# A change to a kernel

A Trainium2 kernel in raw Bass. Each change is traced through the code before it is run; then its result is given, and at the end why.

## The inputs

From the reference program:

~~~python
kernel_name = 'mk_decoder_preln_d4_seqx_r8_1fc3be'
~~~

The reference program's inputs, by name, type and shape:

~~~text
x: float32 [4, 256, 256]
ctx_1024: float32 [4, 256, 128]
fside_BxS2xS2_0: float32 [4, 256, 256]
fside_BxSx2_0: float32 [4, 256, 2]
L0_attn_norm_w: float32 [256]
L0_attn_in_proj_w: float32 [6448, 256]
L0_attn_conv_w: float32 [3072, 4]
L0_attn_conv_b: float32 [3072]
L0_attn_dt_bias: float32 [48]
L0_attn_A_log: float32 [48]
L0_attn_D_param: float32 [48]
L0_attn_inner_norm_w: float32 [3072]
L0_attn_out_proj_w: float32 [256, 3072]
L0_attn_conv_state: float32 [1, 3072, 3]
L0_attn_ssm_state: float32 [1, 48, 128, 64]
L0_xattn_Wq: float32 [128, 128]
L0_xattn_bq: float32 [128]
L0_xattn_Wk: float32 [128, 128]
L0_xattn_bk: float32 [128]
L0_ffn_gate_w: float32 [256, 64]
L0_ffn_gate_proj: float32 [64, 256, 96]
L0_ffn_up_proj: float32 [64, 256, 96]
L0_ffn_down_proj: float32 [64, 96, 256]
L1_attn_Wq: float32 [256, 256]
L1_attn_bq: float32 [256]
L1_attn_Wk: float32 [256, 256]
L1_attn_bk: float32 [256]
L1_attn_Wv: float32 [256, 256]
L1_attn_bv: float32 [256]
L1_attn_Wo: float32 [256, 256]
L1_attn_bo: float32 [256]
L1_xattn_in_proj_w: float32 [256, 128]
L1_xattn_conv_w: float32 [256, 4]
L1_xattn_conv_b: float32 [256]
L1_xattn_x_proj_w: float32 [40, 256]
L1_xattn_dt_proj_w: float32 [256, 8]
L1_xattn_dt_proj_b: float32 [256]
L1_xattn_A_log: float32 [256, 16]
L1_xattn_D: float32 [256]
L1_ffn_weight: float32 [256, 256]
L1_ffn_bias: float32 [256]
L2_attn_Wq: float32 [256, 256]
L2_attn_Wk: float32 [64, 256]
L2_attn_Wv: float32 [64, 256]
L2_attn_Wo: float32 [256, 256]
L2_ffn_w_r: float32 [256]
L2_ffn_b_r: float32 []
L2_ffn_w1: float32 [256, 1024]
L2_ffn_b1: float32 [1024]
L2_ffn_w2: float32 [1024, 256]
L2_ffn_b2: float32 [256]
L3_attn_W_in: float32 [8224, 256]
L3_attn_W_out: float32 [256, 2048]
L3_attn_gamma: float32 [2048]
L3_attn_beta: float32 [2048]
L3_attn_D: float32 [32, 64]
L3_xattn_Wq: float32 [256, 256]
L3_xattn_Wkv: float32 [128, 512]
L3_xattn_Wout: float32 [256, 256]
L3_xattn_bout: float32 [256]
L3_ffn_wg: float32 [256, 8]
L3_ffn_w1: float32 [8, 128, 256]
L3_ffn_w2: float32 [8, 256, 128]
~~~

## The kernel

This version passes the check below. Parts that the changes do not touch are left out, as marked.

~~~python
from contextlib import ExitStack
import numpy as np
import concourse.bass as bass
from concourse import mybir
F32 = mybir.dt.float32
BF16 = mybir.dt.bfloat16
ALU = mybir.AluOpType
ACT = mybir.ActivationFunctionType
AX = mybir.AxisListType.X
P = 128
B = 4
S = 256
D = 256
KT = D // P
# ... lines 15 to 24 left out
SEM_CARRIED = 200
# ... lines 26 to 28 left out
class Stage:
    def __init__(self, nc, name):
        self.nc, self.name, self.stack, self.sems = nc, name, ExitStack(), []
    def __enter__(self):
        return self
    def sem(self, *names):
        new = [self.nc.alloc_semaphore(f"{self.name}_{n}", num=SEM_BASE + len(self.sems) + i)
               for i, n in enumerate(names)]
        self.sems += new
        return new if len(new) > 1 else new[0]
    def sbuf(self, name, shape, dtype=F32):
        return self.stack.enter_context(self.nc.sbuf_tensor(f"{self.name}_{name}", shape, dtype))
    def psum(self, name, shape, dtype=F32):
        return self.stack.enter_context(self.nc.psum_tensor(f"{self.name}_{name}", shape, dtype))
    def block(self):
        return self.nc.Block()
    def __exit__(self, *exc):
        if exc[0] is None:
            self.nc.all_engine_barrier(sems_to_clear=range(SEM_BASE, SEM_BASE + max(1, len(self.sems))))
            for s in self.sems:
# ... lines 49 to 64 left out
def normalize_rms(nc, g, loads, late, residual):
    res, xn, xT = g["res"], g["xn"], g["xT"]
    H = NT // 2
    with Stage(nc, f"ln{g['stage']}") as st:
# ... lines 69 to 78 left out
        with st.block() as block:
            @block.sync
            def _(sp):
                sp.dma_start(norm_w[:, :], g["in"]["norm_w"]).then_inc(loaded, 16)
                for to, of, sem in late[:2]:
# ... lines 84 to 86 left out
                for to, of, sem in late[2:]:
# ... lines 88 to 157 left out
def normalize(nc, g, loads=(), early=None, ones_in=(), mix=None, ahead=0, fill=(0, 0, 0)):
# ... lines 159 to 161 left out
    with Stage(nc, f"ln{g['stage']}") as st:
# ... lines 163 to 172 left out
        with st.block() as block:
# ... lines 174 to 269 left out
            def _(act):
# ... lines 271 to 278 left out
                for h in range(2):
                    act.wait_ge(rstd, h + 1)
                    act.wait_ge(shifted, h + 1)
                    for t in (h * H + 2, h * H + 3):
                        nc.scalar.activation(xn[:, t, :], res[:, t, :], ACT.Identity, bias=shift[:, t:t + 1],
# ... lines 284 to 323 left out
def mamba2(nc, g):
    I = g["in"]
    with Stage(nc, "l0w") as wst:
# ... lines 327 to 332 left out
        w_sems = [nc.alloc_semaphore(f"l0_w{c}", num=SEM_CHUNK + c) for c in range(len(L0_CHUNKS))]
        late = [(w_in[:, :, 2 * L0_I:], I["l0_w_in"][:, :, 2 * L0_I:], w_sems[0])]
        last_in = []
        for c, js in enumerate(L0_CHUNKS):
            for c0 in (L0_I, 0):
                cols = slice(c0 + js[0] * P, c0 + (js[-1] + 1) * P)
                (late if c < 2 else last_in).append((w_in[:, :, cols], I["l0_w_in"][:, :, cols], w_sems[c]))
        normalize_rms(nc, g, [(heads[:, :], I["l0_heads"]), (chan[:, :, :], I["l0_chan"]),
                              (g["identb"][:, :], I["identb"]), (g["maskT"][:, :], I["maskT"]),
                              (g["mask"][:, :], I["mask"])],
                      late, residual)
        mamba2_stream(nc, g, w_in, w_out, h0, chan, heads, w_sems, last_in, residual)
def mamba2_stream(nc, g, w_in, w_out, h0, chan, heads, w_sems, last_in, residual):
    res, xT, xn, ident, maskT = g["res"], g["xT"], g["xn"], g["ident"], g["maskT"]
    I = g["in"]
# ... lines 348 to 351 left out
    CU, RC = 2, 3
# ... lines 353 to 380 left out
    for n in range(FIRST, END):
        for kind, there in (("unit", has(n - 2)), ("element", p_pe(n))):
# ... lines 383 to 391 left out
    with Stage(nc, "l0") as st:
# ... lines 393 to 419 left out
        py = st.psum("py", [P, 512])
# ... lines 421 to 446 left out
        with st.block() as block:
            @block.sync
            def _(sp):
                sp.dma_start(h0[:, :], I["l0_h0"]).then_inc(h0_in, 16)
                for b in range(B):
# ... lines 452 to 456 left out
                    for c in range(NC):
# ... lines 458 to 461 left out
                        units = slice(2 * CU * c, 2 * CU * (c + 1))
                        sp.dma_start(cumR[:, at % RC, :, :],
                                     g["l0_rows"][b % 2, 0, None, units, :].broadcast_to([P, 2 * CU, S])
                                     ).then_inc(rows_in[at % RC], 16)
                        for e in range(2):
                            heads2 = g["l0_rows"][b % 2, 1, units, :].rearrange("(c e) t -> e c t", e=2)[e]
# ... lines 468 to 483 left out
            def _(pe):
# ... lines 485 to 492 left out
                for n in range(FIRST, END):
# ... lines 494 to 503 left out
                    if has(u):
                        b, j = divmod(u, L0_J)
                        pt_free(pt_at["unit", n])
# ... lines 507 to 616 left out
            def _(act):
                nc.scalar.activation(neg_a[:, :], heads[:, 1:2], ACT.Exp).then_inc(neg_exp, 1)
                for n in range(FIRST, END):
# ... lines 620 to 625 left out
                    if has(n):
# ... lines 627 to 631 left out
                        nc.scalar.activation(acc[:, n % RA, :], px[:, n % 2, 0:S], ACT.Identity,
                                             bias=chan[:, n % L0_J, 4:5], scale=chan[:, n % L0_J, 3:4]
                                             ).then_inc(ident_done, 1)
                    u = n - 1
                    if has(u):
# ... lines 637 to 639 left out
                        nc.scalar.activation(sg[:, u % 2, :], th[:, :], ACT.Identity, bias=1.0).then_inc(sg_done, 1)
                    u = n - 2
                    if has(u):
                        act.wait_ge(pt_written, pt_at["unit", n] + 1)
# ... lines 644 to 655 left out
                        for e in range(2):
                            head = 2 * j + e
                            row = cumR[:, slot, 2 * (u % CU) + e, :]
                            last = nc.scalar.activation(dec[:, u % 2, e, 0:S], row, ACT.Relu,
                                                        bias=cum[:, b % 2, 0, head:head + 1])
# ... lines 661 to 687 left out
                    if i is not None:
# ... lines 689 to 691 left out
                        for k in range(2):
                            last = nc.scalar.activation(qk[:, i % 2, k, :], pp[:, k * S:(k + 1) * S], ACT.Identity,
                                                        bias=mix_b[:, k:k + 1])
                        last.then_inc(qk_done, 1)
                    i = mix_at(n, 1)
                    if i is not None:
# ... lines 698 to 700 left out
                        for k in range(KT):
                            nc.scalar.activation(att[:, i % 2, k, :], pE[:, i % 2, k * S:(k + 1) * S], ACT.Exp,
                                                 bias=fac[:, i % 2, 0, k:k + 1],
# ... lines 704 to 713 left out
                    if b is not None:
                        if 3 in ks:
                            if b >= 1:
                                act.wait_ge(cum_done, b)
                            nc.scalar.activation(dt[:, 0, :], pt[0:L0_H, S:2 * S], ACT.Identity,
                                                 bias=heads[:, 0:1]).then_inc(pt_read, 1)
# ... lines 720 to 745 left out
                    if (b is not None and 6 in ks) or (bn is not None and kn == 6):
                        if n > FIRST:
                            nc.scalar.preload_act_table_set(EXP_LN)
                        if b is not None:
                            act.wait_ge(dt_act, 3 * b + 2)
                            nc.scalar.activation(dt[:, 3, :], dt[:, 2, :], ACT.Ln, bias=1.0).then_inc(dt_act, 1)
# ... lines 752 to 816 left out
            def _(dve):
# ... lines 818 to 832 left out
                for n in range(FIRST, END):
# ... lines 834 to 875 left out
                    if has(v):
                        dve.wait_ge(hc_done, v + 1)
                        dve.wait_ge(xf_done, v + 1)
                        dve.wait_ge(pt_written, pt_at["unit", v + 2] + 1)
# ... lines 880 to 939 left out
def turn_over(nc, out, identb, maskT, n):
    for _ in range(n):
        nc.tensor.matmul(out, identb[:, :], maskT[:, None, :].broadcast_to([P, out.shape[1], P]), start=True, stop=True)
# ... lines 943 to 946 left out
def mixture(nc, g):
    res, xT, I = g["res"], g["xT"], g["in"]
    TOK = B * S
    with Stage(nc, "moe") as wst:
# ... lines 951 to 956 left out
        loads = [nc.alloc_semaphore(f"moe_loaded{r}", num=SEM_MOE + r) for r in range(MOE_RING)]
        normalize(nc, g, [(gate[:, :, :], I["moe_gate"])])
        with Stage(nc, "moee") as st:
# ... lines 960 to 965 left out
            def pieces(e):
# ... lines 967 to 991 left out
            with st.block() as block:
# ... lines 993 to 1018 left out
                def _(pe):
# ... lines 1020 to 1025 left out
                    for i in range(U + LAG):
                        if i < U:
                            pe.wait_ge(cast, i + 1)
                            for n, (ps, read, done) in enumerate(((pg, g_read, g_done), (pu, u_read, u_done))):
# ... lines 1030 to 1037 left out
                        if i >= LAG:
                            pe.wait_ge(h_done, i - LAG + 1)
                            for e in experts(i - LAG):
                                for q in range(4):
# ... lines 1042 to 1045 left out
                                    for t in range(2 * q, 2 * q + 2):
                                        parts = pieces(e)
                                        for n, (j, rows) in enumerate(parts):
                                            last = nc.tensor.matmul(
                                                po[:, t, :], hb[rows, j % H, t * P:(t + 1) * P], db[rows, j % H, :],
                                                start=(n == 0), stop=(n == len(parts) - 1))
# ... lines 1052 to 1150 left out
                            dve.wait_ge(inv_done, j + 1)
                            nc.vector.tensor_tensor(gb[:, j % 4, :], gb[:, j % 4, :], ex[:, j % 4, :],
                                                    ALU.mult).then_inc(gated, 1)
                            dve.wait_ge(gated, j + 1)
                            dve.wait_ge(u_read, j + 1)
                            if j >= H:
                                dve.wait_ge(o_done, 4 * before(3 * ((j - H) // 3 + 1)))
                            nc.vector.tensor_tensor(hb[:, j % H, :], gb[:, j % 4, :], ub[:, j % 4, :],
                                                    ALU.mult).then_inc(h_done, 1)
                    for t in range(NT):
                        dve.wait_ge(rounded, t + 1)
                        nc.vector.tensor_tensor(res[:, t, :], res[:, t, :], accb[:, t, :], ALU.add)
TOK = B * S
HALF = TOK // 2
PIECES = 4
PAIRS = ((0, 0), (0, 1), (1, 0), (1, 1), (0, 2), (2, 0))
def head_parts(parts, H, HD):
    rows = min(P, H * HD)
    tiles = H * HD // rows
    flat = parts.rearrange("n w t -> n (w t)")[:, 0:H * HD * TOK]
    return flat.rearrange("n (b f w t) -> n b f w t", b=B, f=tiles, w=rows)
def load_rows(queue, stack, slot, parts, at, u, HD, done, part=slice(0, 1), of=1):
    n, f = stack.shape[2] // of, parts.shape[2] // of
    for c in range(len(PAIRS)):
        queue.dma_start(
# ... lines 1176 to 1183 stand in the diff
    heads, hd = vaug.shape[2], vaug.shape[3] - 1
    with Stage(nc, name) as st:
        qf = st.sbuf("qf", [P, 2, HALF])
        t1 = st.sbuf("t1", [P, HALF])
        rest = st.sbuf("rest", [P, HALF])
        parts = carried["pieces"]
        sent, first_in = carried["sent"], carried["first_in"]
        pm = st.psum("pm", [P, 2, 512])
        pw = st.psum("pw", [P, 2, 512])
        pv = st.psum("pv", [P, 2, 512])
        proj, taken, qf_done, split_done, v_chain, v_proj, v_done = st.sem(
            "proj", "taken", "qf_done", "split_done", "v_chain", "v_proj", "v_done")
        rotated, first_done = st.sem("rotated", "first_done")
        cleared, tables_in = st.sem("cleared", "tables_in")
        def srcs(src, k, cols):
            return src[:, k, cols] if src.shape[1] > 1 else src[:, 0, cols]
        with st.block() as block:
            @block.tensor
            def _(pe):
                for u in steps:
                    if u < len(units):
                        (w, ws, bias, tables, src, out), half = units[u]
                        cols = slice(half * HALF, (half + 1) * HALF)
                        if u >= 2:
                            pe.wait_ge(taken, u - 1)
                        for weight, ps in ((w, pm), (ws, pw)):
                            if weight is None:
                                continue
                            kts = weight.shape[1]
                            for k in range(kts):
                                last = nc.tensor.matmul(ps[0:weight.shape[2], u % 2, :], weight[:, k, :],
                                                        srcs(src, k, cols), start=(k == 0), stop=(k == kts - 1))
                        last.then_inc(proj, 1)
                    if u < NT:
                        if u >= 2:
                            pe.wait_ge(v_done, u - 1)
                        kts = vw.shape[1]
# ... lines 1221 to 1225 left out
            def _(act):
                slots = [(stack, n) for n in range(stacks[0].shape[1]) for stack in stacks]
                def clear(stack, n):
                    flat = stack[:, n, :, :].rearrange("p h t -> p (h t)").bitcast(F32)
                    nc.scalar.activation(flat, g["ones"][:, 0:1].broadcast_to([P, flat.shape[1]]), ACT.Copy,
                                         scale=0.0).then_inc(cleared, 1)
                clear(*slots[0])
                clear(*slots[1])
                for u in steps:
                    if u < len(units):
                        (w, ws, bias, tables, src, out), half = units[u]
                        width = w.shape[2]
                        if rotary:
                            act.wait_ge(rotated, u + 1)
                            if u >= PIECES:
                                act.wait_ge(sent[u % PIECES], 32 * (u // PIECES))
                            nc.scalar.copy(parts[0:width, u % PIECES, 0, :], qf[0:width, u % 2, :]).then_inc(first_done, 1)
                        else:
                            act.wait_ge(proj, u + 1)
                            if u >= 2:
                                act.wait_ge(split_done, u - 1)
                            nc.scalar.activation(qf[0:width, u % 2, :], pm[0:width, u % 2, :], ACT.Identity,
                                                 bias=0.0 if bias is None else bias).then_inc(taken, 1)
                    if u < NT and vb is None:
                        act.wait_ge(v_proj, u + 1)
                        nc.scalar.copy(vaug[:, u, :, 0:hd], pv[:, u % 2, 0:heads * hd].rearrange(
                            "p (h d) -> p h d", d=hd)).then_inc(v_done, 1)
                    if u + 2 < len(slots):
                        clear(*slots[u + 2])
            @block.gpsimd
            def _(pool):
                nc.gpsimd.memset(vaug[:, :, :, hd:hd + 1], 1.0)
# ... lines 1258 to 1269 stand in the diff
                def add_v(t):
                    dve.wait_ge(v_proj, t + 1)
                    nc.vector.tensor_tensor(
                        vaug[:, t, :, 0:hd], pv[:, t % 2, 0:heads * hd].rearrange("p (h d) -> p h d", d=hd),
                        vb.rearrange("p (h d) -> p h d", d=hd), ALU.add).then_inc(v_done, 1)
                if tables_of:
                    dve.wait_ge(tables_in, 16 * len(tables_of))
                def table(a, width, half):
                    if a.shape[1] == S:
                        return a[0:width, None, :].broadcast_to([width, HALF // S, S])
                    return a[0:width, half * HALF:(half + 1) * HALF].rearrange("p (b s) -> p b s", s=S)
                def by_s(a):
                    return a.rearrange("p (b s) -> p b s", s=S)
                def rotate(u):
                    (w, ws, bias, tables, src, out), half = units[u]
                    width = w.shape[2]
                    now = qf[0:width, u % 2, :]
                    dve.wait_ge(proj, u + 1)
                    if u >= 1:
                        dve.wait_ge(rotated, u)
                    link(nc.vector.tensor_tensor(by_s(t1[0:width, :]), by_s(pm[0:width, u % 2, :]),
                                                 table(tables[0], width, half), ALU.mult))
                    nc.vector.tensor_tensor(by_s(now), by_s(pw[0:width, u % 2, :]),
                                            table(tables[1], width, half), ALU.mult).then_inc(taken, 1)
                    dve.wait_ge(taken, u + 1)
                    nc.vector.tensor_tensor(now, now, t1[0:width, :], ALU.add).then_inc(rotated, 1)
                def split(u):
                    (w, ws, bias, tables, src, out), half = units[u]
                    width = w.shape[2]
                    now = qf[0:width, u % 2, :]
                    r, part = rest[0:width, :], [parts[0:width, u % PIECES, n, :] for n in range(3)]
                    if rotary:
                        dve.wait_ge(first_done, u + 1)
                    else:
                        dve.wait_ge(taken, u + 1)
                    if u >= 1:
                        dve.wait_ge(split_done, u)
                    if u >= PIECES:
                        dve.wait_ge(sent[u % PIECES], 32 * (u // PIECES))
                    if not rotary:
                        nc.vector.tensor_copy(part[0], now).then_inc(first_done, 1)
                        dve.wait_ge(first_done, u + 1)
                    link(nc.vector.tensor_tensor(r, now, part[0], ALU.subtract))
                    link(nc.vector.tensor_copy(part[1], r))
                    nc.vector.tensor_tensor(part[2], r, part[1], ALU.subtract).then_inc(split_done, 1)
                for u in range(len(units) + rotary):
                    if rotary and u < len(units):
                        rotate(u)
                    if u >= rotary:
                        split(u - rotary)
                    if vb is not None and u < NT:
                        add_v(u)
                if vb is not None:
                    for t in range(len(units), NT):
                        add_v(t)
            @block.sync
# ... lines 1326 to 1343 stand in the diff
def attend(nc, g, name, H, HD, NKV, causal, scale, qparts, kparts, stacks, vaug, w_out, b_out, carried):
    res, ident, identb = g["res"], g["ident"], g["identb"]
    qs, ks = stacks
    RING = qs.shape[1]
    KR = 96
    REP = H // NKV
    NQ = H // 4
    XR = 8
    AR = 3
    N = B * H
    LAG = H + 12
    AHEAD = 1 if H > 16 else 2
    OUT_AT, TURN_AT, NORM_AT = 5, 8, 9
    MAX_AT, ROWS_AT, O_AT, PROJ_AT, ADD_AT = 1, 7, H + 6, H + 7, H + 8
    with Stage(nc, name) as st:
        vb = st.sbuf("vb", [P, 2, ST, NKV, 32])
        negm = st.sbuf("negm", [P, 2, ST, H])
        mT = st.sbuf("mT", [H, 2, S])
        mrest = st.sbuf("mrest", [H, S])
        mparts = st.sbuf("mparts", [H, 2, 3, S], BF16)
        ex = st.sbuf("ex", [P, XR, ST, S])
        quad = st.sbuf("quad", [P, 2, S])
        rden = st.sbuf("rden", [P, 2, ST, 4])
        o = st.sbuf("o", [P, 2, ST, H * HD])
        oT = st.sbuf("oT", [P, KT, S])
        pA = st.psum("pA", [P, AR, 2, S])
        pS = st.psum("pS", [P, 2, ST, S])
        pV = st.psum("pV", [P, 2, S])
        pX = st.psum("pX", [P, 512])
        pE = st.psum("pE", [P, 512])
        k_in = st.sem(*[f"k_in{u}" for u in range(B)])
        q_in = st.sem(*[f"q_in{u}" for u in range(B)])
        m_rows = st.sem(*[f"m_rows{u}" for u in range(B)])
        (v_in, scored, maxed, m_turned, m_taken, v_chain, m_split, scored2, exp_done, used, quad_copied, quad_turned,
         norm, turned, oT_done, outp, added, measured) = st.sem(
            "v_in", "scored", "maxed", "m_turned", "m_taken", "v_chain", "m_split", "scored2", "exp_done", "used",
            "quad_copied", "quad_turned", "norm", "turned", "oT_done", "outp", "added", "measured")
        STEPS = range(LAG + N + ADD_AT - H + 1)
        def keys(t):
            return P if causal and t == 0 else S
        def quad_at(j, lag):
            q = (j - lag) // 4
            return q if (j - lag) % 4 == 0 and 0 <= q < B * NQ else None
        def batch_at(j, lag):
            u = (j - lag) // H
            return u if (j - lag) % H == 0 and 0 <= u < B else None
# ... lines 1390 to 1402 stand in the diff
                    load_rows(sp, qs, 0, qparts, 0, RING, HD, q_in[RING], part=slice(half, half + 1), of=2)
            @block.gpsimd
            def _(pool):
                nc.gpsimd.memset(vb[:, :, :, :, HD + 1:], 0.0)
                for u in range(B):
                    if u >= 2:
                        pool.wait_ge(used, (u - 1) * NQ)
                    nc.gpsimd.tensor_copy(vb[:, u % 2, :, :, 0:HD + 1], vaug[:, u * ST:(u + 1) * ST, :, :]
                                          ).then_inc(v_in, 1)
            @block.tensor
            def _(pe):
                def first_scores(at):
                    u, n = at // H, at % H
                    t, pair = n // (H // 2), n % (H // 2)
                    if n == 0 and u == 0:
                        pe.wait_ge(carried["first_in"], 16 * 13)
                    if n == 0 and u >= 1:
                        pe.wait_ge(q_in[u], 16 * (6 if u < RING else 12))
                        pe.wait_ge(k_in[u], 16 * (7 if u < RING else 12))
                    if at >= AR:
                        pe.wait_ge(maxed, at - AR + 1)
                    for e in range(2):
                        h = 2 * pair + e
                        last = nc.tensor.matmul(pA[:, at % AR, e, 0:keys(t)], qs[0:KR, u % RING, h, t * P:(t + 1) * P],
                                                ks[0:KR, u % RING, h // REP, 0:keys(t)], start=True, stop=not causal)
                        if causal:
                            last = nc.tensor.matmul(pA[:, at % AR, e, t * P:(t + 1) * P], identb[:, :],
                                                    g["mask"][:, :], start=False, stop=True)
                    last.then_inc(scored, 1)
                def shifted_scores(at):
                    u, h = at // H, at % H
                    if h == 0:
                        pe.wait_ge(m_rows[u], 16 * 3)
                    if at >= 2:
                        pe.wait_ge(exp_done, at - 1)
                    for k in range(ST):
                        q0 = P if causal and k == 1 else 0
                        last = nc.tensor.matmul(pS[:, at % 2, k, q0:S], ks[:, u % RING, h // REP, k * P:(k + 1) * P],
                                                qs[:, u % RING, h, q0:S], start=True, stop=not causal)
                        if causal:
                            last = nc.tensor.matmul(pS[:, at % 2, k, q0:q0 + P], identb[:, :], g["maskT"][:, :],
                                                    start=False, stop=True)
                    last.then_inc(scored2, 1)
                def outputs(at):
# ... lines 1447 to 1483 left out
                    pe.wait_ge(oT_done, u + 1)
                    for t in range(ST):
                        for k in range(KT):
                            last = nc.tensor.matmul(pE[:, t * D:(t + 1) * D], oT[:, k, t * P:(t + 1) * P],
                                                    w_out[:, k, :], start=(k == 0), stop=(k == KT - 1))
                    last.then_inc(outp, 1)
                for i in range(AR - 1):
                    first_scores(i)
                for i in STEPS:
                    j = i - LAG
                    if 0 <= j < N:
                        shifted_scores(j)
                    if i + AR - 1 < N:
                        first_scores(i + AR - 1)
                    if quad_at(j, OUT_AT) is not None:
                        outputs(quad_at(j, OUT_AT))
                    if quad_at(j, TURN_AT) is not None:
                        turn_quad(quad_at(j, TURN_AT))
                    if batch_at(i, H + MAX_AT) is not None:
                        turn_max(batch_at(i, H + MAX_AT))
                    if batch_at(j, O_AT) is not None:
                        turn_o(batch_at(j, O_AT))
                    if batch_at(j, PROJ_AT) is not None:
                        project(batch_at(j, PROJ_AT))
                if name == "l3xa":
# ... lines 1509 to 1514 stand in the diff
                        act.wait_ge(scored2, at + 1)
                        if at >= XR and at % 4 == 0:
                            act.wait_ge(used, (at - XR) // 4 + 1)
                        if causal:
                            nc.scalar.activation(ex[:, at % XR, 0, :], pS[:, at % 2, 0, :], ACT.Exp, scale=scale)
                            nc.scalar.activation(ex[:, at % XR, 1, P:S], pS[:, at % 2, 1, P:S], ACT.Exp,
                                                 scale=scale).then_inc(exp_done, 1)
                        else:
                            nc.scalar.activation(ex[:, at % XR, :, :], pS[:, at % 2, :, :], ACT.Exp,
                                                 scale=scale).then_inc(exp_done, 1)
                    q = quad_at(at, OUT_AT + 1)
                    if q is not None:
                        act.wait_ge(used, q + 1)
                        if q >= 2:
                            act.wait_ge(quad_turned, q - 1)
                        nc.scalar.copy(quad[:, q % 2, :], pV[:, q % 2, :]).then_inc(quad_copied, 1)
                    u = batch_at(i, H + ROWS_AT)
                    if u is not None:
                        act.wait_ge(m_split, u + 1)
                        for n in range(3):
                            act.dma_start(qs[KR + n:KR + n + 1, u % RING, :, :], mparts[:, u % 2, n, :]
                                          ).then_inc(m_rows[u], 16)
                    u = batch_at(at, O_AT)
                    if u is not None:
                        act.wait_ge(turned, u + 1)
# ... lines 1540 to 1544 left out
            def _(dve):
# ... lines 1546 to 1552 left out
                def normalized(at):
# ... lines 1554 to 1556 left out
                    link(nc.vector.reciprocal(rden[:, at % 2, :, :], heads[:, :, :, HD]))
                    for t in range(ST):
                        last = nc.vector.tensor_tensor(
                            o[:, u % 2, t, 4 * q * HD:4 * (q + 1) * HD].rearrange("p (h d) -> p h d", h=4),
                            heads[:, t, :, 0:HD], rden[:, at % 2, t, :, None].broadcast_to([P, 4, HD]), ALU.mult)
                    last.then_inc(norm, 1)
                def split_max(u, step):
                    now, parts = mT[:, u % 2, :], mparts[:, u % 2, :, :]
# ... lines 1565 to 1567 left out
                    elif step == 1:
# ... lines 1569 to 1571 left out
                        nc.vector.tensor_copy(parts[:, 0, :], now).then_inc(m_taken, 1)
                    elif step == 2:
                        dve.wait_ge(m_taken, 5 * u + 2)
                        nc.vector.tensor_tensor(mrest[:, :], now, parts[:, 0, :], ALU.subtract).then_inc(m_taken, 1)
                    elif step == 3:
                        dve.wait_ge(m_taken, 5 * u + 3)
                        nc.vector.tensor_copy(parts[:, 1, :], mrest[:, :]).then_inc(m_taken, 1)
                    elif step == 4:
                        dve.wait_ge(m_taken, 5 * u + 4)
                        nc.vector.tensor_tensor(mrest[:, :], mrest[:, :], parts[:, 1, :], ALU.subtract
                                                ).then_inc(m_taken, 1)
                    else:
                        dve.wait_ge(m_taken, 5 * u + 5)
                        nc.vector.tensor_copy(parts[:, 2, :], mrest[:, :]).then_inc(m_split, 1)
# ... lines 1586 to 1601 left out
                        normalized(quad_at(j, NORM_AT))
                    for step in range(6):
                        if batch_at(i, H + MAX_AT + step) is not None:
                            split_max(batch_at(i, H + MAX_AT + step), step)
                    if batch_at(j, ADD_AT) is not None:
                        residual(batch_at(j, ADD_AT))
                    for step in range(ST + 1):
                        u = batch_at(j, ADD_AT + 2 + step)
                        if u is not None and u < B - 1:
                            if step < ST:
                                dve.wait_ge(added, u + 1)
                                nc.vector.bn_stats(g["stats"][:, ST * u + step, :], res[:, ST * u + step, :]
                                                   ).then_inc(measured, 1)
                            else:
                                dve.wait_ge(measured, ST * (u + 1))
                                for t in range(ST * u, ST * (u + 1)):
                                    nc.vector.bn_aggr(g["mv"][:, t, :], g["stats"][:, t, :])
def causal_attention(nc, g):
    I, xT = g["in"], g["xT"]
    H, HD = 16, 16
    src = xT[:, :, :, :].rearrange("p k b s -> p k (b s)")
    with Stage(nc, "l1") as st:
        w = st.sbuf("w", [P, KT, 4, D])
        bias = st.sbuf("bias", [P, 2, KT])
        rows = st.sbuf("rows", [P, 2, D])
# ... lines 1627 to 1633 stand in the diff
        project_heads(nc, g, "l1p", items, (w[:, :, 2, :], rows[:, 0, :], src, vaug), stacks, *parts, HD, carried)
        attend(nc, g, "l1a", H, HD, H, True, HD ** -0.5, parts[0], parts[1], stacks, vaug, w[:, :, 3, :], rows[:, 1, :],
               carried)
def rotary_attention(nc, g):
    I, xT = g["in"], g["xT"]
    H, HD, NKV = 32, 8, 8
    KD = NKV * HD
    src = xT[:, :, :, :].rearrange("p k b s -> p k (b s)")
    with Stage(nc, "l2") as st:
        w = st.sbuf("w", [P, KT, 3 * D + 3 * KD])
        rope = st.sbuf("rope", [P, 2, 2, S])
# ... lines 1645 to 1651 stand in the diff
                  (rope[:, 0, 0, :], rope[:, 0, 1, :]), src, parts[0][:, :, f, :, :]) for f in range(KT)]
        items.append((w[:, :, k0:k0 + KD], w[:, :, k0 + KD:k0 + 2 * KD], None, (rope[:, 1, 0, :], rope[:, 1, 1, :]), src,
                      parts[1][:, :, 0, :, :]))
        project_heads(nc, g, "l2p", items, (w[:, :, k0 + 2 * KD:k0 + 3 * KD], None, src, vaug), stacks, *parts, HD, carried)
        attend(nc, g, "l2a", H, HD, NKV, False, HD ** -0.5, parts[0], parts[1], stacks, vaug, w[:, :, 2 * D:3 * D], None,
               carried)
def positional_cross(nc, g):
    I, xT = g["in"], g["xT"]
    H, HD = 32, 8
    src = xT[:, :, :, :].rearrange("p k b s -> p k (b s)")
    csrc = g["ctxT"][:, :, :].rearrange("p (k b) s -> p k (b s)", k=1)
    with Stage(nc, "l3x") as st:
        w = st.sbuf("w", [P, KT, 3, D])
        wk = st.sbuf("wk", [P, 1, 3, D])
        rows = st.sbuf("rows", [P, D])
        vaug = st.sbuf("vaug", [P, NT, H, HD + 1])
# ... lines 1668 to 1674 stand in the diff
            tables = (rope[:, 0, :], rope[:, 1, :])
            items = [(w[:, :, 0, f * P:(f + 1) * P], w[:, :, 1, f * P:(f + 1) * P], None, tables, src,
                      parts[0][:, :, f, :, :]) for f in range(KT)]
            items += [(wk[:, :, 0, f * P:(f + 1) * P], wk[:, :, 1, f * P:(f + 1) * P], None, tables, csrc,
                       parts[1][:, :, f, :, :]) for f in range(KT)]
            project_heads(nc, g, "l3xp", items, (wk[:, :, 2, :], None, csrc, vaug), stacks, *parts, HD, carried,
                          [(rope[:, n, :], g["rope"][:, n, :]) for n in range(2)])
        attend(nc, g, "l3xa", H, HD, H, False, HD ** -0.5, parts[0], parts[1], stacks, vaug, w[:, :, 2, :], rows[:, :],
               carried)
TWO_PI = 6.283185307179586
PI_A = 6.28125
PI_B = float(np.float32(np.round((TWO_PI - PI_A) * 2 ** 21) / 2 ** 21))
PI_C = float(np.float32(TWO_PI - PI_A - PI_B))
ROUND = 12582912.0
def axial_angles(nc, dve, link, rope, ang, turns, meta, pos_in, angle):
    limit = float(np.float32(3.1415925))
    dve.wait_ge(pos_in, 32)
    link(nc.vector.tensor_scalar(ang[:, :], ang[:, :], meta[:, 0:1], None, ALU.mult))
    for n, ahead in enumerate((TWO_PI / 4, 0.0)):
        out = rope[:, n, :]
        link(nc.vector.tensor_scalar(turns[:, :], ang[:, :], 1.0 / TWO_PI, ahead / TWO_PI, ALU.mult, ALU.add))
        link(nc.vector.tensor_scalar(turns[:, :], turns[:, :], ROUND, ROUND, ALU.add, ALU.subtract))
        link(nc.vector.scalar_tensor_tensor(out=out, in0=turns[:, :], scalar=-PI_A, in1=ang[:, :],
                                            op0=ALU.mult, op1=ALU.add))
        for piece in (PI_B, PI_C):
# ... lines 1700 to 1706 left out
def mamba1(nc, g):
    res, xT, I = g["res"], g["xT"], g["in"]
    with Stage(nc, "m1w") as wst:
# ... lines 1710 to 1723 left out
        with Stage(nc, "m1a") as st:
# ... lines 1725 to 1733 left out
            (proj, zeroed, raw_done, conv_done, v_chain, gate_sig, sig_done, u_done, xd_proj, xd_done, dt_proj, a_chain,
             soft_done, sent, exp_done, q_done, q_turned) = st.sem(
                "proj", "zeroed", "raw_done", "conv_done", "v_chain", "gate_sig", "sig_done", "u_done", "xd_proj",
                "xd_done", "dt_proj", "a_chain", "soft_done", "sent", "exp_done", "q_done", "q_turned")
            def tokens(half):
                return slice(half * HALF, (half + 1) * HALF)
            def batches(half):
                return slice(half * B // 2, (half + 1) * B // 2)
            with st.block() as block:
# ... lines 1743 to 1771 left out
                def _(act):
# ... lines 1773 to 1786 left out
                    for half in range(2):
                        act.wait_ge(xd_proj, half + 1)
                        nc.scalar.copy(xd[:, tokens(half)], pd[0:M1_R + 2 * M1_N, half, :]).then_inc(xd_done, 1)
                        for n in range(M1_ET):
                            i = M1_ET * half + n
                            act.wait_ge(dt_proj, i + 1)
                            nc.scalar.activation(soft[:, 0, n, tokens(half)], px[:, n, half, :],
                                                 ACT.Identity, bias=chan[:, n, 5:6]).then_inc(a_chain, 1)
# ... lines 1795 to 1801 left out
                            nc.scalar.activation(soft[:, 3, n, tokens(half)], soft[:, 2, n, tokens(half)], ACT.Ln,
                                                 bias=1.0).then_inc(soft_done, 1)
# ... lines 1804 to 1862 left out
                def _(sp):
                    for half in range(2):
                        sp.wait_ge(xd_done, half + 1)
                        sp.dma_start(g["bc_rows"][:, tokens(half)], xd[M1_R:, tokens(half)]).then_inc(sent, 16)
                    sp.wait_ge(sent, 32)
        with Stage(nc, "m1b") as st:
            CH, NCH, R, RD, RH = M1_CH, M1_N // M1_CH, 4, 2, 4
# ... lines 1870 to 1881 left out
            units = [(b, c, n) for b in range(B) for c in range(NCH) for n in range(M1_ET)]
            C0 = M1_R + M1_N
            PAIRS_OF = len(units) // M1_ET
            with st.block() as block:
# ... lines 1886 to 1895 left out
                def _(act):
                    act.wait_ge(zeroed, 1)
                    for i, (b, c, n) in enumerate(units):
# ... lines 1899 to 1905 left out
                def _(pool):
                    for i, (b, c, n) in enumerate(units):
# ... lines 1908 to 1954 left out
                def _(pe):
# ... lines 1956 to 1965 left out
                    def turn(i):
                        b, c, n = units[i]
# ... lines 1968 to 1993 left out
def ternary(nc, g):
    res, xT, I = g["res"], g["xT"], g["in"]
    with Stage(nc, "l1fw") as wst:
        bias = wst.sbuf("bias", [P, D])
        normalize(nc, g, [(bias[:, :], I["l1f_b"])])
        with Stage(nc, "l1f") as st:
            po = st.psum("po", [P, 4, 512])
            v_chain, outp, added, summed = st.sem("v_chain", "outp", "added", "summed")
            with st.block() as block:
# ... lines 2003 to 2016 left out
                def _(pool):
                    for t in range(NT):
                        nc.gpsimd.tensor_tensor(res[:, t, :], res[:, t, :], bias[:, :], ALU.add).then_inc(added, 1)
# ... lines 2020 to 2042 left out
    before = w_out[:, 0, 0:D] if j == 1 else sums[:, 0, :]
    link(nc.vector.tensor_tensor(sums[:, 0, :], before, row, ALU.add))
def half_tokens(nc, g, ahead):
    res, xT, I = g["res"], g["xT"], g["in"]
    with Stage(nc, "l2fw") as wst:
# ... lines 2048 to 2053 left out
        before = wst.sbuf("before", [P, ST, S])
        normalize(nc, g, [(w_r[:, :, :], I["l2f_wr"]), (b_r[:, :], I["l2f_br"]), (before[:, :, :], I["before"]),
                          (w1[:, :, :], I["l2f_w1"]), (b1[:, :], I["l2f_b1"])], ahead=4, fill=FILL)
        with Stage(nc, "l2f") as st:
# ... lines 2058 to 2073 left out
            (scored, score_done, sent, row_in, v_chain, up, h_done, down, taken, out_chain, turned, score_row) = st.sem(
                "scored", "score_done", "sent", "row_in", "v_chain", "up", "h_done", "down",
                "taken", "out_chain", "turned", "score_row")
            pos_in, angle, sine, tables_out, second_in = st.sem("pos_in", "angle", "sine", "tables_out", "second_in")
            with st.block() as block:
                @block.sync
                def _(sp):
# ... lines 2081 to 2085 left out
                    sp.dma_start(g["score_row"].rearrange("a (t p) -> (a t) p", p=P), by_tile[:, :]).then_inc(sent, 16)
                    sp.wait_ge(sent, 16)
# ... lines 2088 to 2125 left out
                def _(act):
                    for u in range(2 * MOD_FT):
                        f, half = u // 2, u % 2
                        act.wait_ge(up, u + 1)
                        nc.scalar.activation(hT[:, f, half * HALF:(half + 1) * HALF], ph[:, u % 4, :],
                                             ACT.Gelu_apprx_tanh, bias=b1[:, f:f + 1]).then_inc(h_done, 1)
# ... lines 2132 to 2173 left out
def top_experts(nc, g):
    res, xT, I = g["res"], g["xT"], g["in"]
    with Stage(nc, "l3fw") as wst:
# ... lines 2177 to 2182 left out
        with Stage(nc, "l3f") as st:
# ... lines 2184 to 2196 left out
            with st.block() as block:
# ... lines 2198 to 2232 left out
                def _(act):
                    act.wait_ge(shifted, 1)
                    nc.scalar.activation(gs[:, :, :], gs[:, :, :], ACT.Exp).then_inc(exp_done, 1)
                    for e in range(TOP_E):
                        for half in range(2):
# ... lines 2238 to 2240 left out
                            nc.scalar.activation(hT[:, e % 2, half * HALF:(half + 1) * HALF], ph[:, half, :],
# ... lines 2242 to 2281 left out
def quant_experts(nc, g):
    res, xT, I, ctxT = g["res"], g["xT"], g["in"], g["ctxT"]
    ident, identb, ones = g["ident"], g["identb"], g["ones"]
    LAST = 2 * B - 1
    with Stage(nc, "l2xw") as wst:
        wgu = wst.sbuf("wgu", [P, KT, B, S])
        normalize(nc, g, [(wgu[:, :, :, :], I["l2x_gu"])], ahead=6)
        with Stage(nc, "l2x") as st:
# ... lines 2290 to 2330 left out
            with st.block() as block:
# ... lines 2332 to 2419 left out
                def _(act):
# ... lines 2421 to 2433 left out
                    def integers(u):
                        act.wait_ge(clamped, u + 1)
                        nc.scalar.activation(q[:, u, :, 0:cols(u)], rnd[:, u, :, 0:cols(u)], ACT.Identity,
                                             bias=unround[:, 0:1]).then_inc(q_done, 1)
# ... lines 2438 to 2441 left out
                    def sigmoid(u):
# ... lines 2443 to 2446 left out
                        nc.scalar.activation(sig[:, u, :, :], sig[:, u, :, :], ACT.Ln,
                                             bias=ones[:, 0:1]).then_inc(soft_done, 1)
# ... lines 2449 to 2622 left out
def half_tokens_then_mamba3(nc, g):
    with Stage(nc, "l3w") as wst:
# ... lines 2625 to 2629 left out
        w_in_in = nc.alloc_semaphore("l3_w_in_in", num=SEM_EARLY)
        out_in = nc.alloc_semaphore("l3_out_in", num=SEM_LATE)
# ... lines 2632 to 2649 left out
def load_decay_rows(queue, m, rows, c, done):
    heads = slice(2 * L3_CU * c, 2 * L3_CU * (c + 1))
    queue.dma_start(m["cumR"][:, c % L3_RC, :, :], rows[None, heads, :].broadcast_to([P, 2 * L3_CU, S])).then_inc(done, 16)
def mamba3_heads(nc, g, name, m):
# ... lines 2654 to 2658 left out
    with Stage(nc, name) as st:
# ... lines 2660 to 2670 left out
        py = st.psum("py", [P, 512])
# ... lines 2672 to 2683 left out
        with st.block() as block:
# ... lines 2685 to 2693 left out
            def _(pe):
                for j in range(L3_J + 1):
                    if j < L3_J:
                        if j >= 1:
                            pe.wait_ge(bc_done, j)
                        for n, c0 in enumerate((BC, CC)):
# ... lines 2700 to 2740 left out
            def _(act):
                def decays(j):
# ... lines 2743 to 2745 left out
                    for e in range(2):
                        last = nc.scalar.activation(dec[:, j % 2, e, P:S], cumR[:, j // L3_CU % L3_RC, 2 * (j % L3_CU) + e, P:S],
                                                    ACT.Exp, bias=cumN[:, 0, 2 * j + e:2 * j + e + 1])
# ... lines 2749 to 2962 left out
def lay_out(inputs):
    bf16 = mybir.dt.np(BF16)
    v = {k: np.asarray(a) for k, a in inputs.items()}
    def tiles(a):
        return np.ascontiguousarray(a.reshape(-1, P, *a.shape[1:]).swapaxes(0, 1))
# ... lines 2968 to 2971 left out
        at = np.arange(heads * hd).reshape(heads // n, n, hd)
# ... lines 2973 to 3054 left out
def build(nc, I, out):
    ctx = ExitStack()
    g = {"in": I}
    def sbuf(name, shape, dtype=F32):
        return ctx.enter_context(nc.sbuf_tensor(name, shape, dtype))
    with ctx:
# ... lines 3061 to 3064 left out
        g["rope"] = nc.dram_tensor("rope_tables", (P, 2, TOK), F32, kind="Internal").ap()
        g["parts"] = [nc.dram_tensor(f"parts_{n}", (3, D, B * S), BF16, kind="Internal").ap() for n in "qk"]
# ... lines 3067 to 3076 left out
        g["x_in"] = [nc.alloc_semaphore(f"x_in{h}", num=SEM_START + h) for h in range(2)]
        g["ident_in"] = nc.alloc_semaphore("ident_in", num=SEM_START + 2)
# ... lines 3079 to 3113 left out
def kernel(**inputs):
# ... lines 3115 to 3118 left out
    I = {name: nc.dram_tensor(f"in_{name}", a.shape, mybir.dt.from_np(a.dtype), kind="ExternalInput").ap()
         for name, a in arrays.items()}
    out = nc.dram_tensor("out", (B, S, D), F32, kind="ExternalOutput").ap()
    build(nc, I, out)
    result = run_bass_kernel_spmd(nc, [{f"in_{n}": a for n, a in arrays.items()}], core_ids=[0])
    return result.results[0]["out"]
~~~

## The check

Each version is built for the chip and then run in the instruction-level simulator with its race detector on. The run must end, and the outputs must be finite and agree with the reference within bounds. A version can fail by a data race, a semaphore race, a deadlock, NaN or inf, wrong values, a read of memory that it has not written, or a refusal by the build. The simulator fills memory that was never written with NaN and refuses most reads of bytes that still belong to an earlier tile.

## Change 1, to the kernel above

~~~diff
--- before.py
+++ after.py
@@ -1176,8 +1176,15 @@
             stack[c:6 * HD:len(PAIRS), slot, part.start * n:part.stop * n, :].rearrange("d (f h) t -> d f (h t)", f=f),
             parts[PAIRS[c][at], u, part.start * f:part.stop * f, :, :].rearrange("f (d h) t -> d f (h t)", d=HD)
         ).then_inc(done, 16)
+def send_pieces(queue, carried, u, unit):
+    (w, ws, bias, tables, src, out), half = unit
+    for e in range(2):
+        queue.dma_start(out[:, 2 * half + e, :, :].rearrange("n w t -> w n t"),
+                        carried["pieces"][0:w.shape[2], u % PIECES, :, e * S:(e + 1) * S]
+                        ).then_inc(carried["sent"][u % PIECES], 16)
 def project_heads(nc, g, name, items, v, stacks, qparts, kparts, HD, carried, tables_of=()):
     units = [(item, half) for half in range(2) for item in items]
+    carried["units"] = units
     steps = range(max(len(units), NT))
     rotary = items[0][3] is not None
     vw, vb, vsrc, vaug = v
@@ -1258,12 +1265,9 @@
                 pool.wait_ge(cleared, 2)
                 pool.dma_start(stacks[1][96:99, 0, :, :], g["in"]["ones_rows2"][:, 0:stacks[1].shape[2], :]
                                ).then_inc(first_in, 16)
-                for n in range(PIECES):
-                    sends = len(range(n, len(items), PIECES))
-                    if sends:
-                        pool.wait_ge(sent[n], 32 * sends)
+                for n in range(KT):
+                    pool.wait_ge(sent[n], 32)
                 load_rows(pool, stacks[0], 0, qparts, 0, 0, HD, first_in)
-                load_rows(pool, stacks[1], 0, kparts, 1, 0, HD, first_in)
             @block.vector
             def _(dve):
                 link = in_order(dve, v_chain)
@@ -1326,18 +1330,17 @@
             def _(sp):
                 for to, of in tables_of:
                     sp.dma_start(to, of).then_inc(tables_in, 16)
-                for u, ((w, ws, bias, tables, src, out), half) in enumerate(units):
-                    width = w.shape[2]
+                for u in range(len(items)):
                     sp.wait_ge(split_done, u + 1)
-                    for e in range(2):
-                        sp.dma_start(out[:, 2 * half + e, :, :].rearrange("n w t -> w n t"),
-                                     parts[0:width, u % PIECES, :, e * S:(e + 1) * S]
-                                     ).then_inc(sent[u % PIECES], 16)
-def carry(nc, st, name, at, units):
+                    send_pieces(sp, carried, u, units[u])
+                sp.wait_ge(cleared, 2)
+                for n in range(KT, len(items)):
+                    sp.wait_ge(sent[n], 32)
+                load_rows(sp, stacks[1], 0, kparts, 1, 0, HD, first_in)
+def carry(nc, st, name, at):
     sems = [nc.alloc_semaphore(f"{name}_{n}", num=SEM_CARRIED + (PIECES + 1) * at + i)
             for i, n in enumerate(("sent0", "sent1", "sent2", "sent3", "first_in"))]
-    return {"pieces": st.sbuf("pieces", [P, PIECES, 3, HALF], BF16), "sent": sems[:PIECES], "first_in": sems[PIECES],
-            "units": units}
+    return {"pieces": st.sbuf("pieces", [P, PIECES, 3, HALF], BF16), "sent": sems[:PIECES], "first_in": sems[PIECES]}
 def head_stacks(st, H, NKV):
     ring = B if H + NKV <= 40 else 3
     return st.sbuf("qs", [P, ring, H, S], BF16), st.sbuf("ks", [P, ring, NKV, S], BF16)
@@ -1390,13 +1393,17 @@
         with st.block() as block:
             @block.sync
             def _(sp):
+                units = carried["units"]
                 for u in range(1, RING):
                     if u == 2:
+                        for late in range(len(units) // 2, len(units)):
+                            send_pieces(sp, carried, late, units[late])
                         for n in range(PIECES):
-                            sp.wait_ge(carried["sent"][n], 32 * len(range(n, carried["units"], PIECES)))
+                            sp.wait_ge(carried["sent"][n], 32 * len(range(n, len(units), PIECES)))
                     load_rows(sp, ks, u, kparts, 1, u, HD, k_in[u])
-                    load_rows(sp, qs, u, qparts, 0, u, HD, q_in[u])
                     sp.dma_start(ks[KR:KR + 3, u, :, :], g["in"]["ones_rows2"][:, 0:NKV, :]).then_inc(k_in[u], 16)
+                    if u >= 2:
+                        load_rows(sp, qs, u, qparts, 0, u, HD, q_in[u])
                 for half in range(2 if RING < B else 0):
                     sp.wait_ge(used, (half + 1) * NQ // 2)
                     load_rows(sp, ks, 0, kparts, 1, RING, HD, k_in[RING], part=slice(half, half + 1), of=2)
@@ -1509,6 +1516,7 @@
                     turn_over(nc, pX[:, :].rearrange("p (n c) -> p n c", c=P), identb, g["maskT"], FILL[0])
             @block.scalar
             def _(act):
+                load_rows(act, qs, 1, qparts, 0, 1, HD, q_in[1])
                 for i in STEPS:
                     at = i - LAG
                     if 0 <= at < N:
@@ -1627,7 +1635,7 @@
         vaug = st.sbuf("vaug", [P, NT, H, HD + 1])
         normalize(nc, g, [(w[:, :, :, :], I["l1_w"]), (bias[:, :, :], I["l1_b"]), (rows[:, :, :], I["l1_rows"])])
         stacks = head_stacks(st, H, H)
-        carried = carry(nc, st, "l1", 0, 8)
+        carried = carry(nc, st, "l1", 0)
         parts = [head_parts(g["parts"][n], H, HD) for n in range(2)]
         items = [(w[:, :, n, f * P:(f + 1) * P], None, bias[:, n, f:f + 1], None, src, parts[n][:, :, f, :, :])
                  for n in range(2) for f in range(KT)]
@@ -1645,7 +1653,7 @@
         vaug = st.sbuf("vaug", [P, NT, NKV, HD + 1])
         normalize(nc, g, [(w[:, :, :], I["l2_w"]), (rope[:, :, :, :], I["l2_rope"])], ahead=6)
         stacks = head_stacks(st, H, NKV)
-        carried = carry(nc, st, "l2", 1, 6)
+        carried = carry(nc, st, "l2", 1)
         parts = [head_parts(g["parts"][0], H, HD), head_parts(g["parts"][1], NKV, HD)]
         k0 = 3 * D
         items = [(w[:, :, f * P:(f + 1) * P], w[:, :, D + f * P:D + (f + 1) * P], None,
@@ -1668,7 +1676,7 @@
         normalize(nc, g, [(w[:, :, :, :], I["l3x_w"]), (wk[:, :, :, :], I["l3x_wk"]), (rows[:, :], I["l3x_row"])],
                   ahead=6)
         stacks = head_stacks(st, H, H)
-        carried = carry(nc, st, "l3x", 2, 8)
+        carried = carry(nc, st, "l3x", 2)
         parts = [head_parts(g["parts"][n], H, HD) for n in range(2)]
         with Stage(nc, "l3xr") as rt:
             rope = rt.sbuf("rope", [P, 2, TOK])
~~~

### Trace

1. The hunks, in order.
- H1: new `send_pieces`: two DMAs from `pieces` slot `u % PIECES` to DRAM `out[:, 2*half+e]`, each +16 on `sent[u % PIECES]`. `carried["units"]` now holds the list of units.
- H2 (pool, `project_heads`): waits `sent[n] >= 32` for n < KT only. The K load of batch 0 leaves this queue.
- H3 (sync, `project_heads`): sends only units `0..len(items)-1` (half 0), waits on `cleared` and `sent[KT..]`, then loads K batch 0 on `first_in`. `carry` loses `units`.
- H4 (sync, `attend`): the half-1 sends are issued at `u == 2`. The `ones_rows2` DMA moves ahead, and the Q load is kept only for u >= 2.
- H5 (scalar, `attend`): Q load of batch 1 into `qs` slot 1, on `q_in[1]`.
- H6 to H8: the three `carry` calls drop the count.

2. Counts per layer, with KT = 2 and PIECES = 4.
- l1: items = 2 × KT = 4 (q0, q1, k0, k1), units = 8, not rotary. H + NKV = 32, so RING = 4.
- l2: items = 3 (q0, q1, k), units = 6, rotary. H + NKV = 40, so RING = 4.
- l3x: items = 4, units = 8, rotary. H + NKV = 64, so RING = 3.
- `units` lists half 0 first, so units `0..len(items)-1` write batches 0 and 1, and the rest write batches 2 and 3.

3. Slot reuse in `pieces`: does any wait in `project_heads` depend on a send that now comes only in `attend`?
- The waits are `dve.wait_ge(sent[u % PIECES], 32 * (u // PIECES))` and the same line on act, for u >= 4.
- l1 and l3x: u = 4, 5, 6, 7 wait for `sent[0..3] >= 32`. Units 0 to 3 are sent in `project_heads` and give 32 each. All four are met.
- l2: u = 4 waits on `sent[0] >= 32` (unit 0), and u = 5 on `sent[1] >= 32` (unit 1). Both are sent in `range(3)`.
- l2 unit 3 belongs to half 1 and takes slot 3 with no wait, since u < PIECES. It is not sent until `attend`, and no unit 7 exists to overwrite it.
- No unit has u // 4 = 2, so nothing waits for 64 there. There is no cycle: the send of u needs `split_done >= u+1`, which for u < 4 needs no `sent`.

4. The late units must survive until sent.
- l1 and l3x: units 4 to 7 occupy slots 0 to 3, one each. l2: units 3, 4, 5 occupy slots 3, 0, 1.
- `pieces` is allocated from the outer stage in `carry`, so it outlives `project_heads`.
- The late sends carry no `split_done` wait. The writers are DVE and act instructions of the projection stage, and `Stage.__exit__` runs `all_engine_barrier` before the `attend` block begins. That barrier line is the ordering. The rest of `__exit__` is left out.
- The `sent` semaphores sit at `SEM_CARRIED + 5*at + i` (200 to 214), and the barrier clears from `SEM_BASE`. The value of `SEM_BASE` is left out. The unchanged `first_in` wait in `attend` already needs these numbers to survive the barrier.

5. Waits on `sent` before the batch 0 loads.
- Pool waits on `sent[0]` and `sent[1]` at 32, which are q0 and q1 of half 0, and then reads `qparts`. Q is fully written for batches 0 and 1.
- Sync waits on `sent[2]` and `sent[3]` (l1, l3x) or `sent[2]` (l2), the K items, and then reads `kparts`.
- Can 32 be met by a mix of increments? Within the projection stage each `sent[n]` now receives exactly two DMAs, so 32 means both landed. The Trainium skill, "DMA: Bandwidth & Descriptors", warns that a semaphore shared by DMAs in flight together can reach a partial count early, so for those only their full total is safe, and these waits are at that total.
- The second pair on `sent[n]` is issued after the barrier, later than every wait at 32.

6. Destination of the moved K load.
- `slots` starts with (qs, 0) and (ks, 0). `clear(*slots[0])` and `clear(*slots[1])` give `cleared` the values 1 and 2.
- `sp.wait_ge(cleared, 2)` precedes the load into `ks` slot 0. Later clears touch `slots[u + 2]`, which are slots 1 and up.
- The load writes rows `c:6*HD:6`, at most row 95 for HD = 16. The pool's ones DMA writes rows 96 to 98, so the two are disjoint.
- `first_in` still collects 1 + 6 + 6 = 13 DMAs, which matches `16 * 13`. It now has increments from the pool queue and the sync queue. The only printed wait is at 208, the total.
- Both sides are BF16, so no cast is involved and the sync queue is legal.

7. Sync queue in `attend`, by trip.
- u = 1: K batch 1 is read from `kparts`. Sync itself waited on the K `sent` semaphores in the previous stage. `k_in[1]` gets 6 + 1 = 7 DMAs, which matches `16 * 7`.
- u = 2: late sends, then the totals. With 8 units each `sent[n]` is waited at 64. With 6 units the values are 64, 64, 32, 32. For l2 these are slot 0 (units 0, 4), slot 1 (1, 5), slot 2 (2) and slot 3 (3), which agrees.
- Then come K (7 DMAs) and Q (6 DMAs) for batch 2. u = 3 is the same for RING = 4.
- For RING = 3, batch 3 loads after `used`, later on the same sequencer than the totals.
- The late sends write DRAM batches 2 and 3. Batch 1 loads may be in flight. `head_parts` splits as `(b f w t)` with b outermost, so the ranges are disjoint.
- Slots 0 and 1 are read by the late sends only after the overwrite of steps 3 and 4.

8. The Q load of batch 1 on the scalar queue.
- Source: `qparts` batch 1, written by the `e = 1` sends of units 0 and 1. Act waits on these directly only in rotary layers: u = 4 and 5 wait on `sent[0]` and `sent[1]` at 32.
- In l1 act has no such wait. Pool and DVE both waited on those values before the stage barrier, and act passes that barrier before its first `attend` instruction. The order holds through the barrier.
- Destination: `qs` slot 1, cleared as `slots[2]` by act at step u = 0 of the earlier stage, behind the same barrier.
- Rows below 96 are written here, and the later `m_rows` DMAs write rows 96 to 98.
- `q_in[1]` gets 6 DMAs from one queue, which matches `16 * 6`. It is a plain copy, legal from act, which already issues DMAs here. It has no wait, so the following `scored2` wait is not blocked.

9. Reuse across layers of `g["parts"]`. All late sends are waited for at u = 2, which exists as RING >= 3. The readers of each batch are waited for by the PE through `q_in`, `k_in` and `first_in`. No DMA outlives `attend`. `carried["units"]` is set before `attend` reads it, and no memory is added.

10. Weighing. No wait lacks its increments, and every count matches its constant. The riskiest new accesses are the late `send_pieces` reads of `pieces` and the act-queue read of `qparts` batch 1 in l1, both without a wait of their own. Both are closed by `all_engine_barrier` in `Stage.__exit__`, the second together with `pool.wait_ge(sent[n], 32)`. The forecast is a pass.

Verdict before the run: it passes the check (chance of passing: 85 in 100).

### Result

The version failed with a semaphore race.

~~~text
SemaphoreRace: SP (I-14498) increments semaphore 204:l1_first_in from 112 to 128 and is not ordered after Pool (I-14517)'s wait for it >= 112, which can be met by Pool (I-14379) (incremented it to 16), Pool (I-14382) (incremented it to 32), Pool (I-14383) (incremented it to 48), Pool (I-14384) (incremented it to 64), Pool (I-14385) (incremented it to 80), Pool (I-14386) (incremented it to 96), Pool (I-14387) (incremented it to 112) and also by Pool (I-14382) (incremented it to 32), Pool (I-14383) (incremented it to 48), Pool (I-14384) (incremented it to 64), Pool (I-14385) (incremented it to 80), Pool (I-14386) (incremented it to 96), Pool (I-14387) (incremented it to 112) and this update: on hardware the wait may pass after either.
~~~

## Trying a fix

The message concerns l1. Pool (I-14517) waits for `first_in` >= 112; its seven counted DMAs are Pool's ones row and six Q loads, 7 × 16 = 112. SP (I-14498) adds another 16. `load_rows(sp, stacks[1], 0, kparts, 1, 0, HD, first_in)` set this off: SP's increments follow neither Pool's wait nor all the counted ones, so six Pool DMAs plus one from SP can satisfy it. Pool's printed block has no such wait; it likely comes from the block's end. Before the change all 13 DMAs were Pool's. The K load needs its own count. A stage semaphore, awaited at 6 × 16 = 96 by SP before the barrier, supplies it and needs no further carried number; PE's 13 becomes 7. `q_in[1]` and the other moved counts each keep one queue.

~~~diff
--- before.py
+++ after.py
@@ -1202,5 +1202,5 @@
             "proj", "taken", "qf_done", "split_done", "v_chain", "v_proj", "v_done")
         rotated, first_done = st.sem("rotated", "first_done")
-        cleared, tables_in = st.sem("cleared", "tables_in")
+        cleared, tables_in, first_k = st.sem("cleared", "tables_in", "first_k")
         def srcs(src, k, cols):
             return src[:, k, cols] if src.shape[1] > 1 else src[:, 0, cols]
@@ -1337,5 +1337,6 @@
                 for n in range(KT, len(items)):
                     sp.wait_ge(sent[n], 32)
-                load_rows(sp, stacks[1], 0, kparts, 1, 0, HD, first_in)
+                load_rows(sp, stacks[1], 0, kparts, 1, 0, HD, first_k)
+                sp.wait_ge(first_k, 16 * len(PAIRS))
 def carry(nc, st, name, at):
     sems = [nc.alloc_semaphore(f"{name}_{n}", num=SEM_CARRIED + (PIECES + 1) * at + i)
@@ -1423,5 +1424,5 @@
                     t, pair = n // (H // 2), n % (H // 2)
                     if n == 0 and u == 0:
-                        pe.wait_ge(carried["first_in"], 16 * 13)
+                        pe.wait_ge(carried["first_in"], 16 * 7)
                     if n == 0 and u >= 1:
                         pe.wait_ge(q_in[u], 16 * (6 if u < RING else 12))
~~~

Only Pool now increments `first_in`, to 112, and PE waits for that total. SP sees all 96 of `first_k` before the stage barrier, so `ks` slot 0 is written before PE reads it and the semaphore is idle when cleared. The projection stage holds 12 semaphores, fewer than the 30 of `attend`. The remaining risk is a fault the first message hid, in the late sends or the scalar queue's Q load; a pass is likely. Chance of passing: 84 in 100.

The patched version passed the check.

The pass shows the `first_in` race gone with the late sends and the scalar queue's Q load kept; the patched version was not run on a chip. Separate counts cure the fault. SP's wait on `first_k` adds order that a carried semaphore would spare: the K load of batch 0 must now land before the projection stage ends, where no printed line of change 1 held it. Where Pool's wait sits stays a guess about code that is not printed.

## Why change 1 failed

The rule that decides is that an increment which a `>=` wait did not count makes no such semaphore race with it when ordered after the wait, or after the increments that the wait counted. SP's K load had neither order. The Trainium skill, "DMA: Bandwidth & Descriptors", likewise warns that DMAs sharing a semaphore can fill each other's count. Before the change a single issuing queue held the whole of `first_in`.

Harm on a chip is unsettled: the PE's wait at 208 still covered the data, and what the Pool wait guards is not printed.

The trace in hindsight. Step 6 went wrong: "It now has increments from the pool queue and the sync queue. The only printed wait is at 208, the total." It saw the new sharing and closed on the absence of another printed wait, assuming that nothing else waits on `first_in`.

The Pool wait itself is not printed. The code did show three things:
- `first_in` went from one issuing queue to two, 7 DMAs and 6.
- No line orders the second group after the first.
- Step 4 had noted that the rest of `__exit__` is left out.

The point should have stayed open, and step 10 should have ranked it as the riskiest change instead of the late sends, which the patched version keeps unchanged along with the act-queue load.

One small slip: in step 5, l2's `sent[3]` receives no DMA in the projection stage, not two.

To carry over. When a change moves some DMAs to another issuing queue but keeps their completion semaphore, check whether any wait can fall below the semaphore's total, such as at one queue's subtotal, including a wait at the end of the stage that the kernel text does not show. Such a wait escapes this semaphore race if each DMA increment that it does not count is ordered after the wait or after the increments that it counts. A visible wait at the grand total does not settle that.
